# A change to a kernel

A Trainium2 kernel in raw Bass. Each change is traced through the code before it is run; then its result is given, and at the end why.

## The inputs

From the reference program:

~~~python
kernel_name = 'mk_decoder_preln_d4_seqx_r8_3a02b1'
~~~

The reference program's inputs, by name, type and shape:

~~~text
x: float32 [16, 64, 128]
ctx_1024: float32 [16, 64, 128]
mask_Bx1x1xS2_ff0: float32 [16, 1, 1, 64]
L0_attn_w_qkv: float32 [384, 128]
L0_attn_w_proj: float32 [128, 128]
L0_attn_b_proj: float32 [128]
L0_attn_q_gamma: float32 [8]
L0_attn_q_beta: float32 [8]
L0_attn_k_gamma: float32 [8]
L0_attn_k_beta: float32 [8]
L0_xattn_wq: float32 [128, 128]
L0_xattn_wk: float32 [128, 128]
L0_xattn_wv: float32 [128, 128]
L0_xattn_fc_w: float32 [128, 128]
L0_xattn_fc_b: float32 [128]
L0_xattn_rel_table: float32 [511, 16]
L0_ffn_router_weight: float32 [64, 128]
L0_ffn_expert_bias: float32 [64]
L0_ffn_w1: float32 [64, 128, 64]
L0_ffn_w2: float32 [64, 64, 128]
L0_ffn_sw1: float32 [256, 128]
L0_ffn_sw2: float32 [128, 256]
L1_attn_w_qkv: float32 [128, 384]
L1_attn_scale: float32 [16, 1, 1]
L1_attn_w_out: float32 [128, 128]
L1_attn_b_out: float32 [128]
L1_xattn_tgt_bias: float32 [1, 1, 64, 64]
L1_xattn_src_wq: float32 [128, 128]
L1_xattn_src_bq: float32 [128]
L1_xattn_src_wk: float32 [128, 128]
L1_xattn_src_bk: float32 [128]
L1_xattn_src_wv: float32 [128, 128]
L1_xattn_src_bv: float32 [128]
L1_xattn_src_wo: float32 [128, 128]
L1_xattn_src_bo: float32 [128]
L1_xattn_tgt_wq: float32 [128, 128]
L1_xattn_tgt_bq: float32 [128]
L1_xattn_tgt_wk: float32 [128, 128]
L1_xattn_tgt_bk: float32 [128]
L1_xattn_tgt_wv: float32 [128, 128]
L1_xattn_tgt_bv: float32 [128]
L1_xattn_tgt_wo: float32 [128, 128]
L1_xattn_tgt_bo: float32 [128]
L1_xattn_lstm_w: float32 [384, 512]
L1_xattn_lstm_b: float32 [512]
L1_xattn_ffn_w1: float32 [128, 512]
L1_xattn_ffn_b1: float32 [512]
L1_xattn_ffn_w2: float32 [512, 128]
L1_xattn_ffn_b2: float32 [128]
L1_ffn_ln1_g: float32 [128]
L1_ffn_ln1_b: float32 [128]
L1_ffn_Wqkv: float32 [128, 384]
L1_ffn_Wproj: float32 [128, 128]
L1_ffn_ln2_g: float32 [128]
L1_ffn_ln2_b: float32 [128]
L1_ffn_Wgate: float32 [128, 8]
L1_ffn_W1: float32 [8, 128, 512]
L1_ffn_b1: float32 [8, 512]
L1_ffn_W2: float32 [8, 512, 128]
L1_ffn_b2: float32 [8, 128]
L2_attn_W: float32 [128, 128]
L2_attn_b: float32 [128]
L2_xattn_w_q: float32 [128, 128]
L2_xattn_w_k: float32 [128, 128]
L2_xattn_w_v: float32 [128, 128]
L2_xattn_w_o: float32 [128, 128]
L2_ffn_gate_w: float32 [128, 16]
L2_ffn_gate_b: float32 [16]
L2_ffn_ew1: float32 [16, 128, 256]
L2_ffn_ew3: float32 [16, 128, 256]
L2_ffn_ew2: float32 [16, 256, 128]
L2_ffn_sw1: float32 [2, 128, 256]
L2_ffn_sw3: float32 [2, 128, 256]
L2_ffn_sw2: float32 [2, 256, 128]
L3_attn_Wq: float32 [128, 1024]
L3_attn_Wk: float32 [128, 1024]
L3_attn_Wv: float32 [128, 1024]
L3_attn_Wb: float32 [128, 8]
L3_attn_Wa: float32 [128, 8]
L3_attn_A_log: float32 [8]
L3_attn_dt_bias: float32 [8]
L3_attn_Wg: float32 [128, 1024]
L3_attn_o_norm_w: float32 [128]
L3_attn_Wo: float32 [1024, 128]
L3_attn_W_fc: float32 [128, 512]
L3_attn_W_proj: float32 [512, 128]
L3_xattn_Wq: float32 [128, 128]
L3_xattn_bq: float32 [128]
L3_xattn_Wk: float32 [128, 128]
L3_xattn_bk: float32 [128]
L3_xattn_Wv: float32 [128, 128]
L3_xattn_bv: float32 [128]
L3_xattn_Wo: float32 [128, 128]
L3_xattn_bo: float32 [128]
L3_ffn_w_gate: float32 [384, 128]
L3_ffn_w_up: float32 [384, 128]
L3_ffn_w_down: float32 [128, 384]
~~~

## The kernel

This version passes the check below. Parts that the changes do not touch are left out, as marked.

~~~python
from contextlib import ExitStack, contextmanager
import numpy as np
import concourse.bass as bass
from concourse import mybir
ALU = mybir.AluOpType
ACT = mybir.ActivationFunctionType
AX = mybir.AxisListType
F32 = mybir.dt.float32
UINT = mybir.dt.uint32
INT = mybir.dt.int32
BF16 = mybir.dt.bfloat16
P = 128
SEQ = 64
BATCH = 16
TOK = BATCH * SEQ
TILES = TOK // P
# ... lines 17 to 55 left out
    at, out = 0, {}
# ... lines 57 to 104 left out
class Chain:
    def __init__(self, eng, sem, base=0):
        self.eng, self.sem, self.base, self.n = eng, sem, base, 0
    def mark(self, ins):
        ins.then_inc(self.sem, 1)
        self.n += 1
    def join(self):
        self.eng.wait_ge(self.sem, self.base + self.n)
    def step(self, ins):
        self.mark(ins)
        self.join()
def decoder_kernel(nc, d, out, first=0, last=12):
# ... lines 117 to 130 left out
    with ctx:
        PS = ctx.enter_context(nc.psum_tensor("PS", [P, 8, HALF], F32))
# ... lines 133 to 137 left out
        XN = XNR[:, :, 0:P]
        XR = sb("XR", [P, TILES, P])
        HT = sb("HT", [P, TOK])
        CT = sb("CT", [P, TOK])
        QT = sb("QT", [P, TOK])
        KT = sb("KT", [P, TOK])
# ... lines 144 to 150 left out
        mv = sb("mv", [P, TILES, 2])
        rstd = sb("rstd", [P, TILES])
        idle = sb("idle", [P, 1])
# ... lines 154 to 157 left out
        ROOM = sb("ROOM", [P, 4096])
# ... lines 159 to 170 left out
        ident = cst("ident")
# ... lines 172 to 248 left out
        def normalize(src, dst, dstT, eps, gain=None, shift=None, rms=False, counted=False, beside=None):
# ... lines 250 to 287 left out
        def normalize_twice(src, mid, dst, dstT, eps, eps2, gain=None, shift=None, rms=False, load=None):
# ... lines 289 to 351 left out
        def normalize_and_project(q_item, k_item, values, counted):
            with phase("stat", "rooted", "normed", "turned", "copied", "twice", "made", "evac", "vmade", "vevac") as (block, s):
# ... lines 354 to 390 left out
                def _(dve):
# ... lines 392 to 394 left out
                    def evacuate(item, made):
                        dst, _, _, bias, factor = item
# ... lines 397 to 410 left out
        def project(items, values=None):
            with phase("made", "evac", "twice", "vmade", "vevac") as (block, s):
# ... lines 413 to 437 left out
                def evacuate(eng, n):
                    dst, wt, src, bias, factor = items[n]
# ... lines 440 to 443 left out
                def _(dve):
                    for n in range(len(items)):
                        o, i, bias, factor = evacuate(dve, n)
# ... lines 447 to 455 left out
        def token_qk(wq, wk, wv, rotate_norm, factor):
# ... lines 457 to 465 left out
            with phase("made", "copied", "vec", "rooted", "ready", "turned", "evac", "twice", "vmade", "vevac") as (block, s):
# ... lines 467 to 488 left out
                def _(act):
# ... lines 490 to 500 left out
                    for n in range(2):
                        act.wait_ge(s["turned"], TILES * (n + 1))
                        dst = (QT, KT)[n]
# ... lines 504 to 543 left out
        def attend(wo, dst, bias=None, bias_row=None, value_bias=None, fresh=False, load=None):
            LAST = TILES + 2
            with phase("masked", "scored", "vec", "subbed", "exped", "turned", "copied", "mixed", "normed",
# ... lines 547 to 570 left out
                def _(pe):
# ... lines 572 to 623 left out
                    def turn_out(t):
                        pe.wait_ge(s["normed"], t + 1)
                        if t > 0:
                            pe.wait_ge(s["added"], t)
                        pe.transpose(PS[:, 7, P:2 * P], ON[t % 2], ident).then_inc(s["oturned"], 1)
                    def project_out(t):
                        pe.wait_ge(s["ocopied"], t + 1)
                        pe.matmul(PS[:, 7, 0:P], OT[t % 2], wo, start=True, stop=True).then_inc(s["projected"], 1)
# ... lines 632 to 659 left out
                        dve.tensor_tensor(dst[:, t, :], dst[:, t, :], PS[:, 7, 0:P], ALU.add).then_inc(s["added"], 1)
# ... lines 661 to 691 left out
        def lstm_scales(pool, sem):
            gates = lambda a: a.rearrange("p (q g u) -> p q g u", q=4, g=4)
# ... lines 694 to 700 left out
        def turn(src, dstT, scales=None):
            with phase("turned", "copied", "scaled") as (block, s):
                if scales is not None:
                    @block.gpsimd
                    def _(pool):
                        scales(pool, s["scaled"])
                @block.tensor
                def _(pe):
                    busy(pe, 7, 4)
                    for t in range(TILES):
                        pe.transpose(PS[:, t // 4, (t % 4) * P:(t % 4 + 1) * P], src[:, t, :], ident)\
                          .then_inc(s["turned"], 1)
                    busy(pe, 7, 4)
                @block.scalar
                def _(act):
                    for h in range(2):
                        act.wait_ge(s["turned"], 4 * h + 4)
                        act.activation(dstT[:, h * HALF:(h + 1) * HALF], PS[:, h, :], ACT.Copy).then_inc(s["copied"], 1)
                    act.wait_ge(s["copied"], 2)
# ... lines 720 to 915 left out
        def sparse_experts(E, rows, chunks, gated, weights, loaded, table, xs, ys, XS, YS, XT, HID, G, gain, shift, bias, b2,
# ... lines 917 to 921 left out
            first = [f"first{t}" for t in range(TILES)]
            moved_in = [f"moved_in{k}{h}" for k in range(2) for h in range(2)]
            with phase("labelled", "vec", "renamed", "second", "turned", "moved", "made", "acted", "ready", "ymade", "kept",
# ... lines 925 to 928 left out
                per = 2 if gated else 4
# ... lines 930 to 1016 left out
                def _(act):
# ... lines 1018 to 1029 left out
                    for e in range(E):
# ... lines 1031 to 1036 left out
                        else:
                            for i in range(2):
                                act.wait_ge(s["made"], 2 * e + i + 1)
                                for c in range(2):
                                    k = 2 * i + c
                                    act.activation(hid(e, k), up(e, i)[:, c, :], ACT.Gelu,
                                                   bias=bias[:, 4 * e + k:4 * e + k + 1]).then_inc(s["acted"], 1)
# ... lines 1044 to 1092 left out
                            dve.tensor_tensor(half(X), half(X), half(G[k]), ALU.add).then_inc(s["summed"], 1)
# ... lines 1094 to 1115 left out
        def l2_ffn(counted):
# ... lines 1117 to 1123 left out
            def weights(e):
# ... lines 1125 to 1177 left out
        def l2_attn(counted):
# ... lines 1179 to 1185 left out
            with phase("scored", "vec", "exped", "weighed", "mixed") as (block, s):
# ... lines 1187 to 1204 left out
                def _(act):
# ... lines 1206 to 1208 left out
                    act.activation(WW, WW, ACT.Exp).then_inc(s["exped"], 1)
# ... lines 1210 to 1226 left out
        def l0_ffn(counted):
# ... lines 1228 to 1236 left out
            halves = lambda a: a.rearrange("p (a b) -> p a b", a=2)
            UNITS, PAIRS = 8, 4
            def spread(sp, pair):
                for e in range(2):
                    row = gates_dram[2 * pair + e:2 * pair + e + 1, :].broadcast_to([64, TOK])
                    sp.dma_start(GB[pair % 4][64 * e:64 * e + 64, :], row).then_inc(gate_loaded[pair % 4], 16)
# ... lines 1243 to 1254 left out
            def shared_curves(act, made, curved):
                for c in range(2):
                    act.wait_ge(made, c + 1)
                    act.activation(halves(SH[c]), PS[:, 2 + 2 * c:4 + 2 * c, :], ACT.Gelu_apprx_tanh).then_inc(curved, 1)
                act.wait_ge(curved, 2)
            route(HT, w("L0f_router"), 64, 6, "sigmoid", 48, fetch_first, (shared_products, shared_curves))
            with phase("turned_gates", "copied_gates", "stored", "made", "acted", "ready", "ymade",
# ... lines 1262 to 1277 left out
                def _(pe):
# ... lines 1279 to 1308 left out
                    mm.then_inc(s["turned"], 1)
                @block.scalar
                def _(act):
                    act.wait_ge(s["turned_gates"], 1)
                    act.activation(halves(GF), PS[0:64, 4:6, :], ACT.Copy).then_inc(s["copied_gates"], 1)
# ... lines 1314 to 1321 left out
                def _(dve):
# ... lines 1323 to 1327 left out
                    dve.tensor_copy(halves(YT), PS[:, 6:8, :]).then_inc(s["copied"], 1)
                    dve.wait_ge(s["turned"], 1)
                    x = X[:, :, :].rearrange("p (a t) f -> p a (t f)", a=2)
                    dve.tensor_tensor(x, x, PS[:, 0:2, :], ALU.add).then_inc(s["added"], 1)
                    dve.wait_ge(s["added"], 1)
        def l1_xattn(counted):
# ... lines 1334 to 1354 left out
            def quantise_weights(dve, k, sem):
# ... lines 1356 to 1365 left out
                elif k < 6:
                    ins = dve.tensor_tensor(by32(WF)[:, h, :], raw[:, h, :], spread32(IB, h), ALU.mult)
# ... lines 1368 to 1371 left out
                elif k < 10:
                    ins = dve.scalar_tensor_tensor(out=by32(WF)[:, h, :], in0=by32(WF)[:, h, :], scalar=7.0,
                                                   in1=spread32(MB, h), op0=ALU.min, op1=ALU.mult)
                ins.then_inc(sem, 1)
            with phase("gates", "opened", "gfree", "cell", "tanhed", "made", "hidden", "quantised", "wturned",
                       "wcopied") as (block, s):
                @block.tensor
                def _(pe):
                    def inputs(step):
                        bank = PS[:, step % 2, 0:P]
# ... lines 1382 to 1391 left out
                    for step in range(1, SEQ):
# ... lines 1393 to 1396 left out
                        mm.then_inc(s["gates"], 1)
# ... lines 1398 to 1405 left out
                def _(act):
                    for step in range(SEQ):
# ... lines 1408 to 1410 left out
                        else:
                            act.wait_ge(s["gates"], step)
                        act.activation(g[:, 0:P], PS[:, step % 2, 0:P], ACT.Tanh, scale=0.5).then_inc(s["opened"], 1)
                        act.wait_ge(s["cell"], 2 * step + 2)
                        act.activation(TC, G[1 - step % 2][:, P:P + 32], ACT.Tanh, scale=0.5).then_inc(s["tanhed"], 1)
                        if step in (40, 42, 44):
                            a, b = GROUPS9[(step - 40) // 2]
                            act.wait_ge(s["wturned"], b)
                            act.activation(w("L3f_w")[:, a * P:b * P], PS[:, 4 + a // 4, 0:(b - a) * P], ACT.Copy)\
                               .then_inc(s["wcopied"], 1)
                @block.vector
                def _(dve):
# ... lines 1423 to 1442 left out
                    dve.wait_ge(s["wcopied"], 3)
            RR = [BIG[2][:, c * TOK:(c + 1) * TOK] for c in range(4)]
            with phase("made", "evac", "ymade", "based", "added") as (block, s):
                @block.tensor
                def _(pe):
# ... lines 1448 to 1455 left out
                    for t in range(TILES):
                        for c in range(4):
                            mm = pe.matmul(PS[:, 4 + t // 4, (t % 4) * P:(t % 4 + 1) * P], RR[c][:, t * P:(t + 1) * P],
# ... lines 1459 to 1461 left out
                def _(act):
                    for c in range(4):
                        for h in range(2):
                            act.wait_ge(s["made"], 2 * c + h + 1)
                            o = RR[c].rearrange("p (b s) -> p s b", b=BATCH)[:, h * 32:(h + 1) * 32, :]
                            act.activation(o, PS[:, 2 * (c % 2) + h, :].rearrange("p (s b) -> p s b", b=BATCH), ACT.Relu,
                                           scale=0.5, bias=w("c_L1x_b1")[:, c:c + 1]).then_inc(s["evac"], 1)
                @block.gpsimd
                def _(pool):
                    pool.tensor_tensor(X[:, :, :], X[:, :, :],
                                       row("L1x_b2").unsqueeze(1).broadcast_to([P, TILES, P]), ALU.add)\
                        .then_inc(s["based"], 1)
                @block.vector
                def _(dve):
                    dve.wait_ge(s["based"], 1)
                    for h in range(2):
                        dve.wait_ge(s["ymade"], 4 * h + 4)
                        x = X[:, 4 * h:4 * h + 4, :].rearrange("p t f -> p (t f)")
                        dve.tensor_tensor(x, x, PS[:, 4 + h, :], ALU.add).then_inc(s["added"], 1)
                    dve.wait_ge(s["added"], 2)
        EXTRA = sb("EXTRA", [P, 4 * TOK])
        W4 = BIG[3]
        delta_loaded = nc.alloc_semaphore("delta_loaded")
        tiles = lambda a: a.rearrange("p (t f) -> p t f", t=TILES)
        halves = lambda a: a.rearrange("p (a b) -> p a b", a=2)
        half = lambda a, g: a[:, g * HALF:(g + 1) * HALF]
        square = lambda g, t: PS[:, g, (t % 4) * P:(t % 4 + 1) * P]
        each = lambda a: a.unsqueeze(1).broadcast_to([P, TILES, P])
        def delta_heads():
            H, LV = 8, 5
            part = lambda buf, i: buf[:, i * TOK:(i + 1) * TOK]
            SIL = BIG[0][:, :].rearrange("p (t n f) -> p t n f", t=TILES, n=4)
            packed = lambda buf, i: buf[:, i * HALF:(i + 1) * HALF]
            QH, KH = (part(BIG[1], i) for i in range(2))
            DL, DA = packed(BIG[1], 4), packed(BIG[1], 5)
            LL, AT, XX, XXT = (packed(BIG[2], i) for i in range(4))
            OX = part(BIG[2], 2)
            WO, ZZ = (part(EXTRA, i) for i in range(2))
# ... lines 1500 to 1503 left out
            quarter = lambda a, g: a[:, g * 256:(g + 1) * 256]
            corner = lambda g, rows, t: PS[rows, g, (t % 4) * SEQ:(t % 4 + 1) * SEQ]
            SIDES = [slice(b * SEQ, (b + 1) * SEQ) for b in range(PER)]
            level = lambda l: CS[:, C_AT["level"][0] + l * SEQ:C_AT["level"][0] + (l + 1) * SEQ]
            OO = XN[:, :, :]
            small = ROOM[:, :]
            steps = lambda a: a.rearrange("p (t h) -> p t h", t=TILES)
# ... lines 1511 to 1516 stand in the diff
            TABLE_STEPS = 15
            def table_logits(pe, s):
                for t in range(TILES):
                    a = W_AT["L3a_b"][0]
# ... lines 1521 to 1523 left out
            def table_functions(act, s):
                act.wait_ge(s["table_logits"], 1)
                act.activation(LG, PS[:, 0, 0:128].rearrange("p (t n) -> p t n", t=TILES), ACT.Copy)\
                   .then_inc(s["table_act"], 1)
                act.wait_ge(s["table_act"], 1)
                act.activation(BETA, LG[:, :, 0:8], ACT.Sigmoid).then_inc(s["table_act"], 1)
                act.activation(EA, row("L3a_Alog"), ACT.Exp).then_inc(s["table_act"], 1)
                act.wait_ge(s["table_vec"], 2)
                act.activation(E1, NA, ACT.Exp).then_inc(s["table_act"], 1)
                act.wait_ge(s["table_vec"], 3)
                act.activation(SP, U, ACT.Ln).then_inc(s["table_act"], 1)
            def table_decays(dve, s):
                c = Chain(dve, s["table_vec"])
                wide = lambda a: a.unsqueeze(1).broadcast_to([P, TILES, 8])
# ... lines 1538 to 1549 left out
                c.step(dve.tensor_tensor(T1, T1, U, ALU.mult))
                c.step(dve.tensor_scalar(U, U, -1.0, 1.0, ALU.mult, ALU.add))
                c.step(dve.tensor_tensor(SP, SP, U, ALU.mult))
                c.step(dve.tensor_tensor(SP, SP, T1, ALU.add))
# ... lines 1554 to 1566 stand in the diff
                def all_heads(eng, head):
                    for h in range(H):
                        head(h, h < H - 1)
                @block.tensor
                def _(pe):
# ... lines 1572 to 1581 stand in the diff
                                mm = pe.matmul(PS[rows, 6 + n, :], cst(left)[rows, :], right[rows, :], start=True, stop=True)
                            mm.then_inc(s["pairs"], 1)
                    def products(bank, left, right, g):
                        for t in range(4 * g, 4 * g + 4):
                            for rows in SIDES:
                                mm = pe.matmul(corner(bank, rows, t), blocks(left)[rows, t, :], blocks(right)[rows, t, :],
                                               start=True, stop=True)
                        return mm
                    def wide_products(bank, left, right, g):
                        for t in range(4 * g, 4 * g + 4):
                            for rows in SIDES:
                                mm = pe.matmul(square(bank, t)[rows, :], blocks(left)[rows, t, :], right[rows, t, :],
                                               start=True, stop=True)
                        return mm
                    def feature_products(bank, left, right, g):
                        for t in range(4 * g, 4 * g + 4):
                            for b, rows in enumerate(SIDES):
# ... lines 1599 to 1617 stand in the diff
                                for rows in SIDES:
# ... lines 1619 to 1626 stand in the diff
                        for l in range(1, LV):
                            at("masked", l)
                            for g in range(2):
                                if l > 1:
                                    at("t_subbed", 2 * (l - 2) + g + 1)
                                else:
                                    at("xcopied", g + 1)
                                products(g, CC[l], XXT, g).then_inc(s["ymade"], 1)
                            for g in range(2):
# ... lines 1636 to 1644 stand in the diff
                        at("masked", LV)
# ... lines 1646 to 1686 stand in the diff
                        for t in range(first, last):
# ... lines 1688 to 1705 stand in the diff
                        for l in range(1, LV):
# ... lines 1707 to 1712 stand in the diff
                            at("zmade", g + 1)
                            act.activation(half(ZZ, g), PS[:, g, :], ACT.Copy).then_inc(s["zcopied"], 1)
                        for g in range(2):
                            at("wmade", g + 1)
# ... lines 1717 to 1732 stand in the diff
                    def spread(h):
                        for dst, mask in ((GS, "tri_str"), (GU, "tri_inc")):
                            pool.tensor_tensor(blocks(dst), cst(mask).unsqueeze(1).broadcast_to([P, TILES, SEQ]),
                                               G[:, :, bass.ds(h, 1)].broadcast_to([P, TILES, SEQ]), ALU.mult)\
                                .then_inc(s["spread"], 1)
                    def square_low(h):
                        waits(pool, h)("silued", 4)
                        pool.tensor_tensor(SQ2[:, 0:4], SIL[:, 0:4, 0:2, :], SIL[:, 0:4, 0:2, :], ALU.mult)\
# ... lines 1741 to 1753 stand in the diff
                        at("lower", 2)
# ... lines 1755 to 1813 stand in the diff
                            for g in range(2):
                                n = 2 * (l - 1) + g
                                at("t_corrected", n + 1)
                                if l > 1:
                                    at("t_subbed", n - 1)
                                dve.tensor_tensor(quarter(XXT, g), quarter(XXT, g), PS[:, 4 + g, 0:256], ALU.subtract)\
                                    .then_inc(s["t_subbed"], 1)
                                if l < LV - 1:
                                    at("x_corrected", n + 1)
                                    if l > 1:
                                        at("x_subbed", n - 1)
                                    dve.tensor_tensor(quarter(XX, g), quarter(XX, g), PS[:, 2 + g, 0:256], ALU.subtract)\
                                        .then_inc(s["x_subbed"], 1)
                        for g in range(2):
# ... lines 1828 to 1834 stand in the diff
                                c.mark(dve.bn_stats(stats[:, t, :], square(t // 4, t)))
                        c.join()
                        dve.memset(small[:, 740:741], 0.0)
                        for t in range(TILES):
# ... lines 1839 to 1874 stand in the diff
                sp.dma_start(EXTRA[:, 0:TOK], d["L3a_wo"]).then_inc(delta_loaded, 16)
            normalize_twice(X, XR, XN, HT, 1e-5, 1e-6, rms=True, load=load_delta)
            delta_heads()
            normalize(XR, XN, HT, 1e-6, rms=True)
            RR = [BIG[2][:, c * TOK:(c + 1) * TOK] for c in range(4)]
            with phase("made", "rect", "evac", "ymade", "added") as (block, s):
                @block.tensor
                def _(pe):
# ... lines 1883 to 1890 left out
                    for t in range(TILES):
                        for c in range(4):
                            mm = pe.matmul(square(4 + t // 4, t), RR[c][:, t * P:(t + 1) * P],
# ... lines 1894 to 1896 left out
                def _(act):
                    for c in range(4):
                        act.wait_ge(s["made"], c + 1)
                        act.activation(halves(RR[c]), PS[:, 2 * (c % 2):2 * (c % 2) + 2, :], ACT.Relu).then_inc(s["rect"], 1)
                        act.wait_ge(s["rect"], c + 1)
                        act.activation(RR[c], RR[c], ACT.Square).then_inc(s["evac"], 1)
                @block.vector
                def _(dve):
                    whole = lambda a: a[:, :, :].rearrange("p t f -> p (t f)")
                    dve.tensor_tensor(whole(X), whole(X), whole(XR), ALU.add).then_inc(s["added"], 1)
                    dve.wait_ge(s["added"], 1)
                    for h in range(2):
                        dve.wait_ge(s["ymade"], 4 * h + 4)
                        x = X[:, 4 * h:4 * h + 4, :].rearrange("p t f -> p (t f)")
                        dve.tensor_tensor(x, x, PS[:, 4 + h, :], ALU.add).then_inc(s["added"], 1)
                    dve.wait_ge(s["added"], 3)
        def l3_ffn(counted):
            QMAX = 32767.0
            inv_q = float(np.float32(1.0) / np.float32(QMAX))
# ... lines 1916 to 1918 left out
            def warm(pool, sem):
                pool.memset(SC, 1.0).then_inc(sem, 1)
                pool.wait_ge(sem, 1)
                pool.partition_all_reduce(SC[:, 8:9], SC[:, 0:1], P, bass.bass_isa.ReduceOp.max).then_inc(sem, 1)
# ... lines 1923 to 1933 left out
            with phase("biased", "found", "pooled", "vec", "scale", "qin", "made", "copied", "rounded", "qgate", "signed", "qup",
                       "silu", "prod", "qout", "ymade", "added", "stored") as (block, s):
                @block.sync
                def _(sp):
                    for h in range(2):
                        sp.wait_ge(s["added"], h + 1)
# ... lines 1940 to 1942 left out
                def _(pool):
                    pool.memset(BIAS, MAGIC).then_inc(s["biased"], 1)
                    for k in range(5):
                        n = 1 if k == IN else 3
                        pool.wait_ge(s["found"], (1, 4, 7, 10, 13)[k])
                        pool.partition_all_reduce(SC[:, 4 * k:4 * k + n], SC[:, 4 * k:4 * k + n], P,
                                                  bass.bass_isa.ReduceOp.max).then_inc(s["pooled"], 1)
# ... lines 1950 to 1969 left out
                def _(act):
                    for n in range(3):
                        act.wait_ge(s["made"], n + 1)
                        act.activation(both(part(GT, n)), slot(n), ACT.Copy).then_inc(s["copied"], 1)
                    act.activation(idle[:, :], idle[:, :], ACT.Sigmoid)
                    act.wait_ge(s["biased"], 1)
                    act.wait_ge(s["scale"], GATES + 1)
# ... lines 1977 to 1982 left out
                    act.wait_ge(s["scale"], UPS + 1)
# ... lines 1984 to 1986 left out
                    act.wait_ge(s["scale"], SILU + 1)
                    act.activation(part(GT, 2), part(GT, 2), ACT.Identity, bias=BIAS, scale=inverse(SILU))\
                       .then_inc(s["rounded"], 1)
                    act.wait_ge(s["scale"], OUT + 1)
# ... lines 1991 to 1993 left out
                def _(dve):
# ... lines 1995 to 1998 left out
                    def scale(k):
                        dve.wait_ge(s["pooled"], k + 1)
                        if k != IN:
                            c.step(dve.tensor_reduce(top(k), amax(k), AX.X, ALU.max))
                        m = amax(k)[:, 0:1] if k == IN else top(k)
                        c.step(dve.tensor_scalar(unit(k), m, inv_q, 1e-12, ALU.mult, ALU.max))
                        dve.reciprocal(inverse(k), unit(k)).then_inc(s["scale"], 1)
                        dve.wait_ge(s["scale"], k + 1)
                    def spread(k, dst, src):
                        return dve.tensor_scalar(dst, src, inverse(k), MAGIC, ALU.mult, ALU.add)
# ... lines 2009 to 2054 left out
                    for h in range(2):
                        dve.wait_ge(s["ymade"], h + 1)
                        x = X[:, 4 * h:4 * h + 4, :].rearrange("p t f -> p (t f)")
                        dve.tensor_tensor(x, x, PS[:, 4 + h, :], ALU.add).then_inc(s["added"], 1)
# ... lines 2059 to 2175 left out
~~~

## The check

Each version is built for the chip and then run in the instruction-level simulator with its race detector on. The run must end, and the outputs must be finite and agree with the reference within bounds. A version can fail by a data race, a semaphore race, a deadlock, NaN or inf, wrong values, a read of memory that it has not written, or a refusal by the build. The simulator fills memory that was never written with NaN and refuses most reads of bytes that still belong to an earlier tile. The race detector takes semaphore waits and drains, with what follows from them, as order. Queue order serves between TensorE's matmuls and transposes, except in the row-tile case below; on another engine it does not order a compute instruction's write after an earlier compute instruction's read, whatever the distance. It also counts as data races, when nothing orders them, two engines on one PSUM bank and 32-partition quadrant, reads included; two matmuls from different row tiles of one tiling mode into one bank and quadrant; and two Pool instructions in which different Q7 cores both read or both write the same 16 partitions, the cores being counted from each operand's start partition. A wait on an engine's compute instruction covers its earlier compute instructions. Most reads of SBUF or PSUM bytes last written under another tensor's name are refused, padding included.

## Change 1, to the kernel above

~~~diff
--- before.py
+++ after.py
@@ -1511,6 +1511,9 @@
             LG = small[:, 0:128].rearrange("p (t n) -> p t n", t=TILES)
             BETA, G, Z, E1, NA, U, SP, T1 = (steps(small[:, 128 + 64 * i:192 + 64 * i]) for i in range(8))
             RS = small[:, 700:716].rearrange("p (t n) -> p t n", t=TILES)
+            RR, RT = ([small[:, at + 16 * i:at + 16 + 16 * i].rearrange("p (t n) -> p t n", t=TILES) for i in range(2)]
+                      for at in (744, 776))
+            ROW2, ROW1, EPS = small[:, 808:816], small[:, 816:824], small[:, 742:743]
             RO = small[:, 720:728]
             EA = small[:, 730:738]
             SQ2 = small[:, 1024:3072].rearrange("p (t n f) -> p t n f", t=TILES, n=2)
@@ -1554,13 +1557,13 @@
                 c.step(dve.scalar_tensor_tensor(out=SP, in0=Z, scalar=0.0, in1=SP, op0=ALU.max, op1=ALU.add))
                 c.step(dve.scalar_tensor_tensor(out=G, in0=SP, scalar=-1.0, in1=wide(EA), op0=ALU.mult, op1=ALU.mult))
                 assert c.n == TABLE_STEPS
-            per = dict(projected=8, silued=8, squared=1, summed=1, qk_rooted=1, q_scaled=1, k_scaled=1,
+            per = dict(projected=8, silued=8, squared=1, inverted=1, weights=1, qk_rooted=1, scaled=1,
                        spread=2, pairs=2, decayed=2, turned=2, tcopied=2, weighed=2, gram=2, lower=2, level0=2,
                        other=2, xcopied=2, inner=1, attn=1, attn_masked=1, masked=LV, ymade=8, ycopied=8,
                        x_corrected=6, t_corrected=8, x_subbed=6, t_subbed=8, zmade=2, zcopied=2, wmade=2, wcopied=2,
                        vmade=2, delta=2, mixed=2, gated=1, mean_squares=1, o_rooted=1, onormed=2, oturned=2,
                        ocopied=2, out=2, added=2)
-            FRONT, REST = 5, 20
+            gram_bank = lambda h: 4 if h == 0 else 6
             with phase(*per, "vec", "table_logits", "table_act", "table_vec") as (block, s):
                 def waits(eng, h):
                     return lambda name, n: eng.wait_ge(s[name], h * per[name] + n)
@@ -1572,10 +1575,15 @@
                     def project_tile(h, t):
                         if t >= 2:
                             waits(pe, h)("silued", t - 1)
+                        elif h > 0:
+                            waits(pe, h)("decayed", t + 1)
                         pe.matmul(PS[:, 6 + t % 2, :], HT[:, t * P:(t + 1) * P], W4[:, bass.ts(h, HALF)],
                                   start=True, stop=True).then_inc(s["projected"], 1)
                     def pairs(h):
-                        waits(pe, h)("silued", TILES)
+                        if h == 0:
+                            waits(pe, h)("silued", TILES)
+                        else:
+                            waits(pe, h - 1)("attn", 1)
                         for n, (left, right) in enumerate((("tri_inc", GS), ("tri_str", GU))):
                             waits(pe, h)("spread", n + 1)
                             for rows in SIDES:
@@ -1599,19 +1607,42 @@
                                 c = slice(t * P + b * SEQ, t * P + (b + 1) * SEQ)
                                 mm = pe.matmul(corner(bank, rows, t), left[:, c], right[:, c], start=True, stop=True)
                         return mm
-                    def head(h, more):
-                        at = waits(pe, h)
-                        at("k_scaled", 1)
+                    def turn(h):
+                        waits(pe, h)("silued", TILES)
+                        first = 0 if h == 0 else 6
                         for t in range(TILES):
-                            mm = pe.transpose(square(t // 4, t), SIL[:, t, 1, :], ident)
+                            mm = pe.transpose(square(first + t // 4, t), SIL[:, t, 1, :], ident)
                         mm.then_inc(s["turned"], 1)
-                        at("tcopied", 1)
-                        at("q_scaled", 1)
-                        for g in range(2):
-                            feature_products(4 + g, KH, KH, g).then_inc(s["gram"], 1)
+                        if h > 0:
+                            waits(pe, h - 1)("wcopied", 2)
                         for t in range(TILES):
                             mm = pe.transpose(square(2 + t // 4, t), SIL[:, t, 0, :], ident)
                         mm.then_inc(s["turned"], 1)
+                    def gram(h):
+                        waits(pe, h)("tcopied", 1)
+                        for g in range(2):
+                            feature_products(gram_bank(h) + g, KH, KH, g).then_inc(s["gram"], 1)
+                    def turn_out(h):
+                        if h < H - 1:
+                            waits(pe, h + 1)("tcopied", 2)
+                        for g in range(2):
+                            waits(pe, h)("onormed", g + 1)
+                            for t in range(4 * g, 4 * g + 4):
+                                mm = pe.transpose(square(2 + g, t), OO[:, t, :], ident)
+                            mm.then_inc(s["oturned"], 1)
+                    def project_out(h):
+                        for g in range(2):
+                            waits(pe, h)("ocopied", g + 1)
+                            for t in range(4 * g, 4 * g + 4):
+                                mm = pe.matmul(square(4 + g, t), tiles(OX)[:, t, :], WO[:, bass.ts(h, P)],
+                                               start=True, stop=True)
+                            mm.then_inc(s["out"], 1)
+                    def head(h, more):
+                        at = waits(pe, h)
+                        if h > 0:
+                            turn_out(h - 1)
+                        else:
+                            at("tcopied", 1)
                         for g in range(2):
                             at("level0", g + 1)
                             for t in range(4 * g, 4 * g + 4):
@@ -1619,8 +1650,11 @@
                                     mm = pe.matmul(corner(g, rows, t), blocks(XX)[rows, t, :], cst("diag")[rows, :],
                                                    start=True, stop=True)
                             mm.then_inc(s["other"], 1)
+                        if h > 0:
+                            project_out(h - 1)
                         at("decayed", 2)
                         at("tcopied", 2)
+                        at("lower", 2)
                         for g in range(2):
                             mm = feature_products(6 + g, KH, QH, g)
                         mm.then_inc(s["inner"], 1)
@@ -1636,9 +1670,14 @@
                                 at("ycopied", 2 * (l - 1) + g + 1)
                                 if l > 1:
                                     at("x_subbed", 2 * (l - 2) + g + 1)
+                                elif h > 0:
+                                    waits(pe, h - 1)("added", g + 1)
                                 products(4 + g, XX, YY, g).then_inc(s["t_corrected"], 1)
                                 if l < LV - 1:
                                     products(2 + g, YY, XX, g).then_inc(s["x_corrected"], 1)
+                            if l == 2 and more:
+                                pairs(h + 1)
+                        at("scaled", 1)
                         for g in range(2):
                             at("t_subbed", 2 * (LV - 2) + g + 1)
                             wide_products(g, XXT, SIL[:, :, 2, :], g).then_inc(s["zmade"], 1)
@@ -1646,41 +1685,32 @@
                         for g in range(2):
                             products(2 + g, CC[LV], XXT, g).then_inc(s["wmade"], 1)
                         if more:
-                            at("attn", 1)
-                            for t in range(3):
+                            for t in range(4):
                                 project_tile(h + 1, t)
                         for g in range(2):
                             at("zcopied", g + 1)
                             at("wcopied", g + 1)
                             wide_products(4 + g, WW, tiles(ZZ), g).then_inc(s["vmade"], 1)
                         if more:
-                            project_tile(h + 1, 3)
-                            project_tile(h + 1, 4)
+                            for t in range(4, TILES):
+                                project_tile(h + 1, t)
                         at("attn_masked", 1)
                         for g in range(2):
                             at("delta", g + 1)
                             wide_products(g, AT, tiles(ZZ), g).then_inc(s["mixed"], 1)
                         if more:
-                            for t in range(5, TILES):
-                                project_tile(h + 1, t)
-                            pairs(h + 1)
-                        for g in range(2):
-                            at("onormed", g + 1)
-                            for t in range(4 * g, 4 * g + 4):
-                                mm = pe.transpose(square(2 + g, t), OO[:, t, :], ident)
-                            mm.then_inc(s["oturned"], 1)
-                        for g in range(2):
-                            at("ocopied", g + 1)
-                            for t in range(4 * g, 4 * g + 4):
-                                mm = pe.matmul(square(4 + g, t), tiles(OX)[:, t, :], WO[:, bass.ts(h, P)],
-                                               start=True, stop=True)
-                            mm.then_inc(s["out"], 1)
+                            turn(h + 1)
+                            gram(h + 1)
                     table_logits(pe, s)
                     pe.wait_ge(delta_loaded, 32)
                     for t in range(TILES):
                         project_tile(0, t)
+                    turn(0)
+                    gram(0)
                     pairs(0)
                     all_heads(pe, head)
+                    turn_out(H - 1)
+                    project_out(H - 1)
                 @block.scalar
                 def _(act):
                     def silu(h, first, last):
@@ -1688,18 +1718,20 @@
                             waits(act, h)("projected", t + 1)
                             act.activation(BIG[0][:, t * HALF:(t + 1) * HALF], PS[:, 6 + t % 2, :], ACT.Silu)\
                                 .then_inc(s["silued"], 1)
-                    def root_and_decay(h):
-                        waits(act, h)("summed", 1)
-                        act.activation(RS, RS, ACT.Sqrt).then_inc(s["qk_rooted"], 1)
+                    def decays(h):
                         for n, decay in enumerate((DL, DA)):
                             waits(act, h)("pairs", n + 1)
                             act.activation(decay, PS[:, 6 + n, :], ACT.Exp).then_inc(s["decayed"], 1)
+                    def root_norms(h):
+                        waits(act, h)("inverted", 1)
+                        act.activation(RT[h % 2], RR[h % 2], ACT.Sqrt).then_inc(s["qk_rooted"], 1)
+                    def copy_turned(h):
+                        first = 0 if h == 0 else 6
+                        for n, (dst, bank) in enumerate(((KH, first), (QH, 2))):
+                            waits(act, h)("turned", n + 1)
+                            act.activation(halves(dst), PS[:, bank:bank + 2, :], ACT.Copy).then_inc(s["tcopied"], 1)
                     def head(h, more):
                         at = waits(act, h)
-                        at("turned", 1)
-                        act.activation(halves(KH), PS[:, 0:2, :], ACT.Copy).then_inc(s["tcopied"], 1)
-                        at("turned", 2)
-                        act.activation(halves(QH), PS[:, 2:4, :], ACT.Copy).then_inc(s["tcopied"], 1)
                         for g in range(2):
                             at("other", g + 1)
                             act.activation(quarter(XXT, g), PS[:, g, 0:256], ACT.Copy).then_inc(s["xcopied"], 1)
@@ -1707,6 +1739,10 @@
                             for g in range(2):
                                 at("ymade", 2 * (l - 1) + g + 1)
                                 act.activation(quarter(YY, g), PS[:, g, 0:256], ACT.Copy).then_inc(s["ycopied"], 1)
+                            if l == 2 and more:
+                                act.activation(idle[:, :], idle[:, :], ACT.Exp)
+                            if l == 3 and more:
+                                decays(h + 1)
                         if more:
                             act.activation(idle[:, :], idle[:, :], ACT.Silu)
                         for g in range(2):
@@ -1717,16 +1753,19 @@
                             act.activation(quarter(WW, g), PS[:, 2 + g, 0:256], ACT.Copy).then_inc(s["wcopied"], 1)
                         if more:
                             silu(h + 1, 0, TILES)
+                            copy_turned(h + 1)
                         at("mean_squares", 1)
-                        act.activation(RO, RO, ACT.Sqrt).then_inc(s["o_rooted"], 1)
+                        act.activation(RO, RO, ACT.Sqrt, bias=EPS, scale=1.0 / P).then_inc(s["o_rooted"], 1)
+                        if more:
+                            root_norms(h + 1)
                         for g in range(2):
                             at("oturned", g + 1)
                             act.activation(half(OX, g), PS[:, 2 + g, :], ACT.Copy).then_inc(s["ocopied"], 1)
-                        if more:
-                            root_and_decay(h + 1)
                     table_functions(act, s)
                     silu(0, 0, TILES)
-                    root_and_decay(0)
+                    copy_turned(0)
+                    decays(0)
+                    root_norms(0)
                     all_heads(act, head)
                 @block.gpsimd
                 def _(pool):
@@ -1741,13 +1780,16 @@
                             .then_inc(s["squared"], 1)
                     def gates(h):
                         waits(pool, h)("silued", TILES)
+                        if h > 0:
+                            waits(pool, h - 1)("onormed", 2)
                         pool.tensor_tensor(tiles(GW), SIL[:, :, 3, :], each(row("L3a_norm")), ALU.mult)\
                             .then_inc(s["gated"], 1)
                     def head(h, more):
                         at = waits(pool, h)
                         at("decayed", 1)
+                        at("weights", 1)
                         for g in range(2):
-                            b = BETA[:, 4 * g:4 * g + 4, bass.ds(h, 1)].broadcast_to([P, 4, SEQ])
+                            b = ROW2[:, 4 * g:4 * g + 4].unsqueeze(2).broadcast_to([P, 4, SEQ])
                             pool.tensor_tensor(blocks(DL)[:, 4 * g:4 * g + 4, :], blocks(DL)[:, 4 * g:4 * g + 4, :], b,
                                                ALU.mult).then_inc(s["weighed"], 1)
                         all_tiles = lambda m: m.unsqueeze(1).broadcast_to([P, TILES, SEQ])
@@ -1755,59 +1797,65 @@
                         for l in range(1, LV + 1):
                             pool.tensor_tensor(blocks(CC[l]), blocks(LL), all_tiles(level(l)), ALU.mult)\
                                 .then_inc(s["masked"], 1)
-                            if l == 2:
+                            if l == 3:
+                                if more:
+                                    at("pairs", 2)
+                                    spread(h + 1)
                                 at("attn", 1)
                                 pool.tensor_tensor(blocks(AT), blocks(AT), all_tiles(cst("tri_inc")), ALU.mult)\
                                     .then_inc(s["attn_masked"], 1)
+                        gates(h)
                         if more:
-                            spread(h + 1)
                             square_low(h + 1)
-                            at("onormed", 2)
-                            gates(h + 1)
                     pool.wait_ge(s["table_vec"], TABLE_STEPS)
                     spread(0)
                     square_low(0)
-                    gates(0)
                     all_heads(pool, head)
                 @block.vector
                 def _(dve):
                     col = lambda a: a.broadcast_to([P, TILES, P])
-                    beta = lambda h: col(BETA[:, :, bass.ds(h, 1)])
+                    c = Chain(dve, s["vec"])
                     def square_high(h):
                         waits(dve, h)("silued", TILES)
-                        return dve.tensor_tensor(SQ2[:, 4:8], SIL[:, 4:8, 0:2, :], SIL[:, 4:8, 0:2, :], ALU.mult)
-                    def sum_low(h, c):
+                        c.mark(dve.tensor_tensor(SQ2[:, 4:8], SIL[:, 4:8, 0:2, :], SIL[:, 4:8, 0:2, :], ALU.mult))
+                    def sum_low(h):
                         waits(dve, h)("squared", 1)
                         c.mark(dve.tensor_reduce(RS[:, 0:4, :], SQ2[:, 0:4], AX.X, ALU.add))
-                    def scale(h, c):
-                        at = waits(dve, h)
+                    def row_weights(h):
+                        c.join()
                         c.step(dve.tensor_reduce(RS[:, 4:8, :], SQ2[:, 4:8], AX.X, ALU.add))
-                        dve.tensor_scalar(RS, RS, 1e-6, None, ALU.add).then_inc(s["summed"], 1)
-                        at("qk_rooted", 1)
-                        c.step(dve.reciprocal(RS, RS))
-                        dve.tensor_tensor(SIL[:, :, 1, :], SIL[:, :, 1, :], col(RS[:, :, 1:2]), ALU.mult)\
-                            .then_inc(s["k_scaled"], 1)
-                    def scale_q(h, c):
-                        dve.scalar_tensor_tensor(out=SIL[:, :, 0, :], in0=SIL[:, :, 0, :], scalar=float(P) ** -0.5,
-                                                 in1=col(RS[:, :, 0:1]), op0=ALU.mult, op1=ALU.mult)\
-                            .then_inc(s["q_scaled"], 1)
-                        c.mark(dve.tensor_tensor(SIL[:, :, 2, :], SIL[:, :, 2, :], beta(h), ALU.mult))
+                        c.step(dve.tensor_scalar(RS, RS, 1e-6, None, ALU.add))
+                        dve.reciprocal(RR[h % 2], RS).then_inc(s["inverted"], 1)
+                        waits(dve, h)("inverted", 1)
+                        dve.tensor_tensor(ROW2, BETA[:, :, h], RR[h % 2][:, :, 1], ALU.mult).then_inc(s["weights"], 1)
+                    def scale_values(h):
+                        waits(dve, h)("qk_rooted", 1)
+                        c.step(dve.tensor_tensor(ROW1, BETA[:, :, h], RT[h % 2][:, :, 1], ALU.mult))
+                        dve.tensor_tensor(SIL[:, :, 2, :], SIL[:, :, 2, :], col(ROW1.unsqueeze(2)), ALU.mult)\
+                            .then_inc(s["scaled"], 1)
+                    def add_out(h):
+                        for g in range(2):
+                            waits(dve, h)("out", g + 1)
+                            x = XR[:, 4 * g:4 * g + 4, :].rearrange("p t f -> p (t f)")
+                            dve.tensor_tensor(x, x, PS[:, 4 + g, :], ALU.add).then_inc(s["added"], 1)
                     def head(h, more):
                         at = waits(dve, h)
-                        c = Chain(dve, s["vec"], h * (FRONT + REST) + FRONT)
                         for g in range(2):
                             at("gram", g + 1)
                             at("weighed", g + 1)
-                            dve.tensor_tensor(quarter(LL, g), PS[:, 4 + g, 0:256], quarter(DL, g), ALU.mult)\
+                            dve.tensor_tensor(quarter(LL, g), PS[:, gram_bank(h) + g, 0:256], quarter(DL, g), ALU.mult)\
                                 .then_inc(s["lower"], 1)
                             at("lower", g + 1)
                             quad = lambda m: m.unsqueeze(1).broadcast_to([P, 4, SEQ])
                             four = lambda m: quarter(m, g).rearrange("p (t f) -> p t f", t=4)
                             c.step(dve.tensor_tensor(four(XX), four(LL), quad(level(0)), ALU.mult))
                             dve.tensor_tensor(four(XX), quad(cst("diag")), four(XX), ALU.subtract).then_inc(s["level0"], 1)
+                        if h > 0:
+                            add_out(h - 1)
                         at("inner", 1)
                         dve.tensor_tensor(AT.rearrange("p (g f) -> p g f", g=2), PS[:, 6:8, 0:256],
                                           DA.rearrange("p (g f) -> p g f", g=2), ALU.mult).then_inc(s["attn"], 1)
+                        scale_values(h)
                         at("level0", 2)
                         at("xcopied", 2)
                         for l in range(1, LV):
@@ -1828,7 +1876,8 @@
                             at("vmade", g + 1)
                             dve.tensor_tensor(half(ZZ, g), half(ZZ, g), PS[:, 4 + g, :], ALU.subtract).then_inc(s["delta"], 1)
                         if more:
-                            sum_low(h + 1, c)
+                            sum_low(h + 1)
+                            square_high(h + 1)
                         for g in range(2):
                             at("mixed", g + 1)
                             for t in range(4 * g, 4 * g + 4):
@@ -1839,36 +1888,28 @@
                             c.mark(dve.bn_aggr(mv[:, t, :], stats[:, t, :]))
                         c.join()
                         c.step(dve.tensor_tensor(RO, mv[:, :, 0], mv[:, :, 0], ALU.mult))
-                        dve.scalar_tensor_tensor(out=RO, in0=mv[:, :, 1], scalar=1e-6, in1=RO,
-                                                 op0=ALU.add, op1=ALU.add).then_inc(s["mean_squares"], 1)
+                        c.step(dve.tensor_tensor(RO, mv[:, :, 1], RO, ALU.add))
+                        dve.tensor_tensor(RO, RO, RR[h % 2][:, :, 0], ALU.mult).then_inc(s["mean_squares"], 1)
                         if more:
-                            c.mark(square_high(h + 1))
+                            row_weights(h + 1)
                         at("o_rooted", 1)
                         c.step(dve.reciprocal(RO, RO))
+                        c.step(dve.scalar_tensor_tensor(out=RO, in0=RO, scalar=float(P) ** -0.5, in1=RT[h % 2][:, :, 0],
+                                                        op0=ALU.mult, op1=ALU.mult))
                         at("gated", 1)
                         for g in range(2):
                             for t in range(4 * g, 4 * g + 4):
                                 ins = dve.scalar_tensor_tensor(out=OO[:, t, :], in0=square(g, t), scalar=RO[:, t:t + 1],
                                                                in1=tiles(GW)[:, t, :], op0=ALU.mult, op1=ALU.mult)
                             ins.then_inc(s["onormed"], 1)
-                        if more:
-                            scale(h + 1, c)
-                        for g in range(2):
-                            at("out", g + 1)
-                            x = XR[:, 4 * g:4 * g + 4, :].rearrange("p t f -> p (t f)")
-                            dve.tensor_tensor(x, x, PS[:, 4 + g, :], ALU.add).then_inc(s["added"], 1)
-                        at("added", 2)
-                        if more:
-                            scale_q(h + 1, c)
-                        assert c.n == REST + (FRONT if more else 0)
+                    dve.memset(EPS, 1e-6)
                     table_decays(dve, s)
-                    c = Chain(dve, s["vec"])
-                    sum_low(0, c)
-                    c.step(square_high(0))
-                    scale(0, c)
-                    scale_q(0, c)
-                    assert c.n == FRONT
+                    sum_low(0)
+                    square_high(0)
+                    row_weights(0)
                     all_heads(dve, head)
+                    add_out(H - 1)
+                    waits(dve, H - 1)("added", 2)
         def l3_attn(counted):
             def load_delta(sp):
                 sp.dma_start(W4[:, :], d["L3a_w"]).then_inc(delta_loaded, 16)
~~~

### Trace

**Step 1. Hunks in order.**
- 1511: adds `RR`, `RT` (ROOM 744:776, 776:808), `ROW2` 808:816, `ROW1` 816:824, `EPS` 742:743.
- 1554: `per` drops `summed`, `k_scaled`, `q_scaled`; adds `inverted`, `weights`, `scaled`. `gram_bank` is 4 for head 0, else 6.
- 1572: `project_tile` waits on `decayed` for t<2 when h>0; `pairs(h>0)` waits on `attn` of h-1.
- 1599: PE `turn`, `gram`, `turn_out`, `project_out`; banks 0/1 or 6/7, 2/3, 4/5.
- 1619, 1636, 1646: PE head reordered; `pairs(h+1)` at l==2, projection of h+1 after `wmade`, `turn`/`gram` at the end.
- 1688 to 1717: ACT gets `decays`, `root_norms`, `copy_turned`, and `Sqrt` with bias `EPS`.
- 1741, 1755: Pool weighs by `ROW2`, spreads at l==3, and runs `gates(h)` after the mask loop instead of at the end of the previous head.
- 1768 to 1839: DVE normalisation is folded into row factors; `add_out` is deferred to the next head; one `Chain` runs throughout.

**Step 2. New names and space.** Do the new ROOM columns overlap? The eight step buffers end at 640, `RS` is 700:716, `RO` 720:728, `EA` 730:738, the memset column 740:741, `SQ2` 1024:3072. The new columns 742:743 and 744:824 fall between. `dve.memset(EPS, 1e-6)` comes first on DVE, and ACT reads it after `at("mean_squares", 1)`, a later DVE increment. `RR` is written by `reciprocal`, which increments `inverted`; ACT waits `inverted` before `RT`. `ROW2` follows DVE's own wait on `inverted`; Pool waits `weights`. Every new operand has its writer and its wait. The operands are fp32 in SBUF with shapes [P,8] or broadcasts of it, legal on DVE, ACT and Pool.

**Step 3. Algebra.** Does dropping the scaling of q and k keep the values? With r the reciprocal key norm, (I + βr²KKᵀ)w = βrV gives w = r·u, and q·Kᵀw equals the old output short of the query factor. `ROW2` = β·RR is βr², and `ROW1` = β·RT is βr. The output mean square is multiplied by `RR[..0]`, then `scale=1.0 / P` and bias 1e-6 give the old norm; the last factor is `P ** -0.5` times `RT[..0]`. The decay acts elementwise and commutes with these diagonals. The values agree.

**Step 4. Banks 6 and 7.** Take h=1. `pairs(1)` waits `attn` of head 0, so DVE has read `inner`. `project_tile(1,0)` waits `decayed` count 2+1=3, so ACT has read bank 6; tile 1 waits 4 for bank 7. Tiles 2 to 7 wait `silued` 8+t-1, the tile two before. `turn(1)` waits `silued` 16, `gram(1)` waits `tcopied` 2+1=3, and `inner` waits `lower` 4. Each write into these banks follows the last read.

**Step 5. Banks 0 to 5.** Banks 2/3: `turn(1)` waits `wcopied` 2 of head 0 before the q transposes; `turn_out(0)` waits `tcopied` 4; `project_out(0)` waits both `ocopied`, ahead of `x_corrected`. Banks 4/5: `t_corrected` at l=1 waits `added` of head h-1. Banks 0/1: `other(1)` follows `turn_out(0)`, which waited `onormed` 1 and 2, so DVE's reads of `mixed` have ended. For head 0, `at("tcopied", 1)` guards banks 0/1. No PSUM conflict appears.

**Step 6. Progress.** Does any wait close a cycle? PE at l==2 needs `spread(h+1)`; Pool reaches it after masks 1 to 3, which need only `lower` and `pairs` of h. ACT's `decays(h+1)` at l==3 follows. `root_norms(h+1)` needs `inverted`, which DVE gives before it waits `o_rooted`. ACT's `oturned` of h needs `turn_out(h)` in the next PE head, which needs `onormed` and `tcopied(h+1)`; both come earlier in their own queues. The last head uses the trailing `turn_out(H - 1)` and `project_out(H - 1)`. No cycle is found.

**Step 7. SIL across heads.** `SIL` is `BIG[0]` viewed as (t n f) with n=4, so `BIG[0][:, t * HALF:(t + 1) * HALF]` written by `silu(h+1)` covers n=0..3, gate included. Who still reads head h when that write starts?
- q and k: PE read them in `turn(h)`, and the squares of h are over before `weights(h)`.
- v: PE read it for `zmade`, earlier in its queue than the projection of h+1.
- gate: Pool reads `SIL[:, :, 3, :]` in `gates(h)`.

For the gate at h=0, Pool's order is now `weighed`, masks 1, 2, 3, spread(1), the `attn_masked` multiply, masks 4, 5, then `gates(0)` and `square_low(1)`.

ACT's `silu(1,0)` waits `projected` 8+0+1=9. PE raises that at `project_tile(1,0)`, having waited, of Pool's semaphores, only `spread`, `masked` up to LV=5, and, through DVE, `weighed`. Every one of those increments belongs to an instruction before `gates(0)` in Pool's queue. A wait on `masked` 5 covers earlier Pool instructions, not the later gate multiply.

**Step 8. Is there another path from `gates(0)` to `silu(1)`?** `gates` increments `gated`, waited for only by DVE's `at("gated", 1)`, after `at("o_rooted", 1)`. ACT raises `o_rooted` after `silu(h + 1, 0, TILES)` and `copy_turned(h + 1)`, so that wait comes too late. Pool's next increment, `squared` of head 1, itself waits `silued` 8+4. DVE's increments that PE waits for before the projection (`scaled`, `t_subbed` and `attn` among them) precede its `gated` wait. The projections of tiles 4 to 7 add only `zcopied` and `wcopied`, from ACT itself. So for every tile 0..7, Pool's read of head 0's gate and ACT's write of head 1's gate have no order. The Trainium skill's architecture page describes the engines as independent processors that meet only through semaphores.

In the old order, `gates(h+1)` stood at the end of Pool's head h, ahead of all of head h+1's masks, so `masked` LV covered it before the following projection. The move after the loop removed that cover. The same pair repeats for h=1..6; h=7 has no following `silu`.

**Step 9. Remaining reuse.** `GS`/`GU` are rewritten after `at("pairs", 2)`. `DL`/`DA` for h+1 are written after `pairs(h+1)`, itself after `attn(h)`, so `lower` and `attn` have read them. `GW` is guarded by `onormed` of h-1. `CC` masks wait `lower`, which follows `gram(h)` and so the last readers on PE. `ROW1` is reused after later `c.join` waits. Where `GS`, `GU` and `GW` sit in memory is in left-out lines.

**Step 10. Weighing.** The shape, space, bank and progress checks close. One fault stands: Pool's `gates(h)` read of `SIL[:, :, 3, :]` against ACT's `silu(h+1)` write of the same `BIG[0]` bytes, without order on any schedule for heads 0 to 6. Wrong gate values would be possible only in an unlucky timing, so they rank below it. The forecast is a data race in SBUF reported by the detector.

Verdict before the run: it fails with a data race (chance of passing: 4 in 100).

### Result

The version failed with a data race.

~~~text
RaceCondition: Single-core race (core 0)
WRITE(BIG0) without proper synchronization with prior op READ(BIG0) which is Pool instruction #172, but this WRITE is only synchronized with Pool instructions through #171.
Prior Instruction I-14915 :  PL TensorTensor wait:S[silued_35]>=8 out=[dt.float32@KT_set:[[1024, 128], [1, 1024]]] in=[dt.float32@BIG0_set+384:[[4096, 128], [512, 8], [1, 128]], dt.float32@RW_set+896:[[1152, 128], [0, 8], [1, 128]]] op=AluOpType.mult  update:S[gated_35]++1
Current Instruction I-14459 : ACT Activation wait:S[projected_35]>=9 out=[dt.float32@BIG0_set:[[4096, 128], [1, 512]]] in=[dt.float32@PS_set+3072:[[4096, 128], [1, 512]], 0, 1, 0] func=ActivationFunctionType.Silu  update:S[silued_35]++1
~~~

## Trying a fix

Steps 7 and 8 found this fault. Pool #172 is the gate multiply of `gates(0)`, reading `BIG0_set+384`; the write is `silu(1, 0, TILES)` at `projected` 9, ordered only through #171. ACT needs head h's `gated` before overwriting; one wait ahead of `silu(h + 1, 0, TILES)` covers all eight tiles, heads 0 to 6.

~~~diff
--- before.py
+++ after.py
@@ -1753,4 +1753,5 @@
                             act.activation(quarter(WW, g), PS[:, 2 + g, 0:256], ACT.Copy).then_inc(s["wcopied"], 1)
                         if more:
+                            at("gated", 1)
                             silu(h + 1, 0, TILES)
                             copy_turned(h + 1)
~~~

The wait asks for `gated` h + 1, raised by the very multiply that reads the gate. Pool reaches it after `pairs` of h + 1, `attn` of h and `onormed` of h - 1, none of which needs `silu(h + 1)`, so no cycle closes. No count or space changes. The remaining risk is a second race hidden by this one, mainly through the left-out placements of `GS`, `GU` and `CC` after the earlier `spread(h + 1)`. Chance of passing: 82 in 100.

The patched version produced NaN or inf.

~~~text
NonfiniteError: dt.float32@idle_set:[[1, 128], [1, 1]]_acted has 128 nonfinite elements, 100%
~~~

### A second try, on top of the first

The first fault is gone: the run no longer reports BIG0, and another fault now shows. The message names `idle`: an activation wrote 128 nonfinite elements. Change 1 added `act.activation(idle[:, :], idle[:, :], ACT.Exp)` at l == 2 of every head but the last, and the Silu of the same head feeds its result to the next Exp. Taking 0 as a likely start, Exp and Silu give 1 and 0.73, then 2.08 and 1.85, 6.3 and 6.3, about 550 twice; the Exp of head 4 then overflows fp32. The start rests on left-out lines, but Silu hardly lowers a large value, so the growth remains. The repair must bound this feedback and keep the Exp where it stands. A scale of -1.0 does: Silu is never below -0.28, so later results stay between 0 and 1.33. The other printed idle activations, Silu and Sigmoid, do not grow.

~~~diff
--- before.py
+++ after.py
@@ -1741,5 +1741,5 @@
                                 act.activation(quarter(YY, g), PS[:, g, 0:256], ACT.Copy).then_inc(s["ycopied"], 1)
                             if l == 2 and more:
-                                act.activation(idle[:, :], idle[:, :], ACT.Exp)
+                                act.activation(idle[:, :], idle[:, :], ACT.Exp, scale=-1.0)
                             if l == 3 and more:
                                 decays(h + 1)
~~~

With the negated input the values run near 1, 0.73, 0.48, 0.30 and stay bounded over seven heads, so no Exp overflows. Function, position, operands and waits are unchanged, and no printed output reads `idle`. The earlier wait on `gated` stays. The risk left is a fault in heads after the stop, or in values that the earlier run did not reach; Step 3 supports the values. Chance of passing: 86 in 100.

The patched version passed the check.

The run confirms both edits together; the wait alone did not pass, the scale was not run without the wait, and the patched version was not run on a chip. The wait orders the reuse and the scale bounds the feedback: a cure, giving up overlap of `silu(h + 1)` with `gates(h)`. PE could wait before the projection instead. The first forecast's "`pairs` of h + 1" is false: `at("pairs", 2)` counts head h. The first `Exp` result still rests on `idle`'s start value. No printed output reads `idle`, so the scale edit mends no printed result: it removes an overflow in a dummy value, which the check refuses.

## Why change 1 failed

The first deciding rule is the check's: semaphore waits and what follows from them make order. On a chip, the Trainium skill's architecture page says engines run in parallel and meet only through semaphores, so ACT could overwrite gates that Pool has yet to read; no chip run shows how often.

The passing kernel queued `gates(0)` before all heads and `gates(h + 1)` at the end of head h, ahead of the masks that PE waits for, so `at("masked", LV)` covered the read.

The second rule is arithmetic: a dummy activation that writes back into its own input is a recurrence, and the check requires its result to be finite too. Before the change, the per-head `idle` activation printed in ACT's `head` was Silu alone, which does not raise a positive value. The added `Exp` made the recurrence grow, and nothing in the loop resets `idle`.

The trace in hindsight. Steps 7 and 8 decided the first failure. The second was hidden behind it: Step 1 leaves the added idle `Exp` out of its list of ACT changes, and Step 10's "One fault stands" is false, since `idle` overflowed once the race was mended.

Three "only" claims are false, without effect on the race. Step 6, masks "need only `lower` and `pairs` of h": Pool first waits `decayed` 1 and `weights` 1, and `pairs` is waited for after mask 3. Step 7, "only `spread`, `masked` up to LV=5, and, through DVE, `weighed`": `squared` of head 0 also reaches PE, through `inverted`, `qk_rooted` and `scaled`; it too precedes `gates(0)`. Step 8, tiles 4 to 7 "add only `zcopied` and `wcopied`": `project_tile` also waits `silued`, likewise ACT's. Step 2 is also wrong that the new operands are [P,8] or broadcasts of it: the `RR` and `RT` buffers are [P,8,2] and `EPS` is [P,1].

Step 9 left the placement of `GS`, `GU` and `GW` open; the race message shows only that the gate output lies in `KT_set`. The patched version ran all heads and agreed with the reference, as Step 3 argued.

To carry over. When a compute instruction's read is moved later in one engine's queue, find which semaphore count of that engine the next writer of those bytes actually waits for, directly or through other engines, and check that the count's instruction is a compute instruction or a drain that still stands at or after the read in that queue. When an added activation writes its own input in a loop, follow its value through every round, even if no output uses it.
